# A change to a kernel

A Trainium2 kernel in raw Bass. Each change is traced through the code before it is run; then its result is given, and at the end why.

## The inputs

The reference program's inputs, by name, type and shape:

~~~text
L0_attn_x: float32 [16, 512, 256]
L0_attn_Wr: float32 [256, 256]
L0_attn_Wk: float32 [256, 256]
L0_attn_Wv: float32 [256, 256]
L0_attn_Wo: float32 [256, 256]
L0_attn_W1: float32 [1024, 256]
L0_attn_b1: float32 [1024]
L0_attn_W2: float32 [256, 1024]
L0_attn_b2: float32 [256]
L0_attn_ln1_g: float32 [256]
L0_attn_ln1_b: float32 [256]
L0_attn_ln2_g: float32 [256]
L0_attn_ln2_b: float32 [256]
L0_ffn_We: float32 [8, 256, 256]
L0_ffn_be: float32 [8, 256]
L0_ffn_Wg: float32 [256, 8]
L0_ffn_bg: float32 [8]
~~~

## The kernel

This version passes the check below. Parts that the changes do not touch are left out, as marked.

~~~python
from contextlib import ExitStack
import concourse.bass as bass
from concourse import mybir
F32 = mybir.dt.float32
F32R = mybir.dt.float32r
U32 = mybir.dt.uint32
ALU = mybir.AluOpType
ACT = mybir.ActivationFunctionType
P = 128
B, T, D, F, E = 16, 512, 256, 1024, 8
STEPS = 16
N = STEPS * B
CHUNKS = T // STEPS
TILES = N // P
DK = D // P
FK = F // P
RKV_TILES = 3 * DK
EPS = 1e-5
THRESHOLD = 2.0
DECAY = 0.9
COL_H1 = RKV_TILES * B
COL_H2 = COL_H1 + FK * B
COLS = COL_H2 + DK * B
LAG_X = -2
LAG_RKV = -1
LAG_Y = 1
LAG_S = 3
LAG_Z = 5
LAG_M = 6
LAG_F = 7
LIF_BEATS = CHUNKS + 4
FIRST_STEADY = LAG_F
UNROLL = 4
STEADY_TURNS = (CHUNKS - 1 + LAG_RKV + 1 - FIRST_STEADY) // UNROLL
FIRST_DRAIN = FIRST_STEADY + UNROLL * STEADY_TURNS
LAST_FULL = CHUNKS - 1 + LAG_Y
LAST_BEAT = CHUNKS - 1 + LAG_F
C_B1, C_B2, C_G1, C_BE1 = 0, FK, FK + DK, FK + 2 * DK
C_BG = C_BE1 + DK
C_IOTA = C_BG + TILES * E
C_ID = C_IOTA + E
C_G2 = C_ID + P
C_BE2 = C_G2 + D
C_BEXP = C_BE2 + D
C_ALL = C_BEXP + D
PIECE = DK * D
PIECE0 = DK * (D + E)
W1_PIECES = DK * F // PIECE
W2_PIECES = FK * D // PIECE
PIECES = W1_PIECES + W2_PIECES + E
RAW_SLOTS = 4
ROW_HH, ROW_LH, ROW_HL = 0, 32, 64
STACK = ROW_HL + E
STEADY = dict(y=(0, 1, 2, 3, 4), z_sum=5, spikes_h1=7, fin_sum=5,
              gate=(6, 7, 8, 9, 12, 13, 14, 14, 15, 16, 18, 20), add_e0=(18, 22),
              ln1_sum=7, ln1_stats=(8, 9), ln1_aggr=10, ln1_norm=13,
              ln2_stats=(11, 12), ln2_aggr=13, ln2_scale=(16, 17), ln2_add=19,
              ln3_stats=20, ln3_aggr=21, ln3_shift=24, x3_low=30,
              fin_stats=25, fin_aggr=26, fin_shift=28)
FILL = dict(z_sum=-1, y=(-1,) * 5, spikes_h1=-1, fin_sum=-1,
            gate=(4, 5, 6, 7, 9, 10, 10, 11, 12, 13, 17, 18), add_e0=(14, 15),
            ln1_sum=2, ln1_stats=(3, 4), ln1_aggr=5, ln1_norm=9,
            ln2_stats=(0, 1), ln2_aggr=2, ln2_scale=(6, 7), ln2_add=8,
            ln3_stats=9, ln3_aggr=10, ln3_shift=16, x3_low=31,
            fin_stats=25, fin_aggr=26, fin_shift=31)
DRAIN = dict(z_sum=-1, y=(-1,) * 5, spikes_h1=-1, fin_sum=-1,
             gate=(-1, 0, 1, 2, 3, 4, 5, 6, 6, 7, 12, 13), add_e0=(11, 12),
             ln1_sum=-1, ln1_stats=(-1, -1), ln1_aggr=-1, ln1_norm=4,
             ln2_stats=(0, 1), ln2_aggr=2, ln2_scale=(2, 5), ln2_add=8,
             ln3_stats=9, ln3_aggr=10, ln3_shift=14, x3_low=26,
             fin_stats=16, fin_aggr=17, fin_shift=22)
class Beat:
    def __init__(self, k, turn=None):
        self.k, self.turn = k, turn
    @property
    def edge(self):
        return self.turn is None and (self.k < FIRST_STEADY or self.k > LAST_FULL)
    @property
    def halves(self):
        return self.turn is None and self.k < LAG_Z
    def value(self, per, lag, add=0):
        n = per * (self.k - lag) + add
        return n if self.turn is None else self.turn * (UNROLL * per) + n
    def has(self, lag):
        return self.turn is not None or 0 <= self.k - lag < CHUNKS + (lag == LAG_X)
    def lif(self):
        return self.turn is not None or 0 <= self.k < LIF_BEATS
    def chunk(self, lag):
        return self.value(1, lag)
    def slot(self, lag, slots):
        return (self.k - lag) % slots
    def fills(self, add=0):
        if self.turn is not None:
            return self.turn * (UNROLL * 8) + 8 * self.k - 4 + add
        done = lambda lag: min(max(self.k - lag, 0), CHUNKS)
        return 3 * done(LAG_RKV) + 4 * done(LAG_Y) + done(LAG_S) + add
    def w2_fills(self):
        return self.fills(-4 if self.turn is not None or Beat(self.k - 1).has(LAG_Y) else 0)
    def loads(self, lag, slots):
        n = 16 * ((self.k - lag) // slots + 1)
        return n if self.turn is None else self.turn * (16 * UNROLL // slots) + n
def some(n):
    return not isinstance(n, int) or n > 0
def build(nc, x_T, x_tok, w_rkv, w_o, w_1, w_2, w_e0, w_e, consts, out):
    with ExitStack() as ctx:
        def sb(name, shape, dt=F32):
            return ctx.enter_context(nc.sbuf_tensor(name, shape, dt))
        def sem(name):
            return ctx.enter_context(nc.semaphore(name))
# ... lines 110 to 124 left out
        U = sb("U", [P, 2, STEPS, COLS])
        V = sb("V", [P, COLS])
# ... lines 127 to 136 left out
        s1 = sb("s1", [P, FK, N], F32R)
        z = sb("z", [P, DK, N])
        xb = sb("xb", [P, TILES, D])
        w = sb("w", [P, TILES, D])
        x3 = sb("x3", [P, TILES, D])
        x3_hi, x3_lo = sb("x3_hi", [P, 2, DK, N], F32R), sb("x3_lo", [P, 2, DK, N], F32R)
        term = sb("term", [P, RAW_SLOTS, PIECE0])
        psum_terms = sb("psum_terms", [P, TILES, D])
        acc = sb("acc", [P, 2, TILES, D])
        res = sb("res", [P, TILES, D])
        logit = sb("logit", [P, TILES, E])
        top = sb("top", [P, TILES, 8])
        top_at = sb("top_at", [P, TILES, 8], U32)
        top_atf = sb("top_atf", [P, TILES, 2])
# ... lines 151 to 161 left out
        ps_proj = ctx.enter_context(nc.psum_tensor("ps_proj", [P, 2, 2, N], F32))
        ps_attn = ctx.enter_context(nc.psum_tensor("ps_attn", [P, 2, 256], F32))
        ps_zx = ctx.enter_context(nc.psum_tensor("ps_zx", [P, 2, 256], F32))
        ps_e0 = ctx.enter_context(nc.psum_tensor("ps_e0", [P, TILES, 512], F32))
        ps_e = ctx.enter_context(nc.psum_tensor("ps_e", [P, 2, TILES, D], F32))
# ... lines 167 to 176 left out
        out_stored = sem("out_stored")
# ... lines 178 to 185 left out
        ln2_steps, ln3_steps = sem("ln2_steps"), sem("ln3_steps")
        x3T_done, x3_hi_ready, x3_lo_ready = sem("x3T_done"), sem("x3_hi_ready"), sem("x3_lo_ready")
        rstd_ready = [sem(f"rstd_ready{i}") for i in range(4)]
        e0_done, expert_done = sem("e0_done"), sem("expert_done")
        gate_steps, gexp_ready = sem("gate_steps"), sem("gexp_ready")
        gateT_done, gateT_ready, bias_done = sem("gateT_done"), sem("gateT_ready"), sem("bias_done")
        e0_added, term_ready, sum_steps = sem("e0_added"), sem("term_ready"), sem("sum_steps")
        fin_steps, x3_ready, res_ready = sem("fin_steps"), sem("x3_ready"), sem("res_ready")
        dve_waited, pool_waited = sem("dve_waited"), sem("pool_waited")
        Y_STEPS, LN1_STEPS, LN2_STEPS, LN3_STEPS, GATE_STEPS, FIN_STEPS, SUM_STEPS = 7, 7, 8, 5, 17, 6, 7
        GATES_DONE = 15
        def pieces_of(p):
            if p < W1_PIECES:
                s = slice(p * PIECE, (p + 1) * PIECE)
                return w_1[:, s], w1_hi[:, s], w1_lo[:, s], PIECE
            p -= W1_PIECES
            if p < W2_PIECES:
                s = slice(p * PIECE, (p + 1) * PIECE)
                return w_2[:, s], w2_hi[:, s], w2_lo[:, s], PIECE
            p -= W2_PIECES
            if p == 0:
                return w_e0, we0_hi[:, :], we0_lo[:, :], PIECE0
            return w_e[p - 1], we_hi[:, p - 1, :], we_lo[:, p - 1, :], PIECE
        def pieces_in(k):
            per = {-1: range(0, 4), 0: range(4, 8), 1: range(8, 11), 2: range(11, 14), 3: range(14, 16)}
            return per.get(k, range(0))
        def run_beats(eng, beat):
            for k in range(LAG_X, FIRST_STEADY):
                beat(Beat(k))
            with eng.Fori(0, STEADY_TURNS) as turn:
                for u in range(UNROLL):
                    beat(Beat(FIRST_STEADY + u, turn))
            for k in range(FIRST_DRAIN, LAST_BEAT + 1):
                beat(Beat(k))
        block = ctx.enter_context(nc.Block())
        @block.sync
        def _(sp):
            def load_xt(b):
                if some(b.value(1, LAG_X + 1)):
                    sp.wait_ge(x_lo_ready, b.value(1, LAG_X + 1))
                s = b.slot(LAG_X, 2)
                sp.dma_start(xt[:, s], x_T[b.chunk(LAG_X)]).then_inc(xt_loaded[s], 16)
            def beat(b):
                if b.has(LAG_X):
                    load_xt(b)
                if b.turn is None and b.k == LAG_X:
                    for f in range(3):
                        sp.dma_start(wrkv_raw[:, f, :], w_rkv[f]).then_inc(wrkv_loaded[f], 16)
                    sp.dma_start(cst[:], consts).then_inc(consts_loaded, 16)
                    sp.dma_start(wo[:], w_o).then_inc(wo_loaded, 16)
                if b.turn is None:
                    for p in pieces_in(b.k):
                        src, _, _, n = pieces_of(p)
                        if some(p - RAW_SLOTS + 1):
                            sp.wait_ge(split_lo, p - RAW_SLOTS + 1)
                        sp.dma_start(term[:, p % RAW_SLOTS, 0:n], src).then_inc(raw_loaded[p % RAW_SLOTS], 16)
                if b.has(LAG_Y - 1):
                    if some(b.value(LN1_STEPS, LAG_Y, 1)):
                        sp.wait_ge(ln1_steps, b.value(LN1_STEPS, LAG_Y, 1))
                    sp.dma_start(xa[:], x_tok[b.chunk(LAG_Y - 1)]).then_inc(xa_loaded, 16)
                if b.has(LAG_Z - 1):
                    if some(b.value(LN2_STEPS, LAG_Z, LN2_STEPS)):
                        sp.wait_ge(ln2_steps, b.value(LN2_STEPS, LAG_Z, LN2_STEPS))
                    sp.dma_start(xb[:], x_tok[b.chunk(LAG_Z - 1)]).then_inc(xb_loaded, 16)
            run_beats(sp, beat)
        @block.tensor
        def _(pe):
            def split_product(dst, parts):
                mm, n = None, 3 * len(parts)
                i = 0
                for a_hi, a_lo, b_hi, b_lo in parts:
                    for lhs, rhs in ((a_hi, b_hi), (a_lo, b_hi), (a_hi, b_lo)):
                        mm = pe.matmul(dst, lhs, rhs, start=(i == 0), stop=(i == n - 1))
                        i += 1
                return mm
            def proj_bank(b, fill):
                if some(b.fills(fill - 1)):
                    pe.wait_ge(proj_read, b.fills(fill - 1))
                base = b.fills() if b.turn is None else 0
                return (base + fill) % 2
# ... lines 266 to 272 left out
                    def cols(k):
                        c = k * D + e * P
                        return slice(c, c + P)
# ... lines 276 to 279 left out
            def attn(b):
                pe.wait_ge(y_steps, b.value(Y_STEPS, LAG_Y, Y_STEPS))
                if some(b.value(DK, LAG_Y)):
                    pe.wait_ge(x1_ready, b.value(DK, LAG_Y))
                if some(b.value(1, LAG_M)):
                    pe.wait_ge(gateT_ready, b.value(1, LAG_M))
                for j in range(TILES):
                    for k in range(DK):
                        mm = pe.matmul(ps_attn[:, j, :], y[:, k * N + j * P:k * N + (j + 1) * P],
                                       wo[:, k, :], start=(k == 0), stop=(k == DK - 1))
                mm.then_inc(attn_done, 1)
            def transpose4(dst, src_tile, done):
                for i in range(2):
                    for j in range(2):
                        mm = pe.transpose(dst[:, i, j * P:(j + 1) * P], src_tile(i, j), ident)
                mm.then_inc(done, 1)
            def w2(b, fill):
                bank = proj_bank(b, fill)
                pe.wait_ge(s1_ready, b.value(1, LAG_S, 1))
                for e in range(DK):
                    for ft in range(FK):
                        for part, wp in enumerate((w2_hi, w2_lo)):
                            c = ft * D + e * P
                            mm = pe.matmul(ps_proj[:, bank, e, :], wp[:, c:c + P], s1[:, ft, :],
                                           start=(ft == 0 and part == 0), stop=(ft == FK - 1 and part == 1))
                mm.then_inc(proj_filled, 1)
# ... lines 306 to 308 left out
                    def cols(k, e):
                        c = k * F + (2 * f + e) * P
                        return slice(c, c + P)
# ... lines 312 to 324 left out
            def x3_tile(b, lag, k, j):
                s = b.slot(lag, 2)
                return x3_hi[:, s, k, j * P:(j + 1) * P], x3_lo[:, s, k, j * P:(j + 1) * P]
            def expert0(b):
                pe.wait_ge(x3_lo_ready, b.value(1, LAG_M, 1))
                if some(b.value(2, LAG_M)):
                    pe.wait_ge(e0_added, b.value(2, LAG_M))
                for j in range(TILES):
                    mm = split_product(ps_e0[:, j, 0:D + E],
                                       [(*x3_tile(b, LAG_M, k, j), we0_hi[:, k * (D + E):(k + 1) * (D + E)],
                                         we0_lo[:, k * (D + E):(k + 1) * (D + E)]) for k in range(DK)])
                mm.then_inc(e0_done, 1)
            def expert(b, e):
                if some(b.value(E - 1, LAG_M, e - 2)):
                    pe.wait_ge(term_ready, b.value(E - 1, LAG_M, e - 2))
                bank = (b.slot(LAG_M, 2) * (E - 1) + e - 1) % 2
                for j in range(TILES):
                    mm = split_product(ps_e[:, bank, j, :],
                                       [(*x3_tile(b, LAG_M, k, j), we_hi[:, e - 1, k * D:(k + 1) * D],
                                         we_lo[:, e - 1, k * D:(k + 1) * D]) for k in range(DK)])
                mm.then_inc(expert_done, 1)
            def gates_T(b):
                pe.wait_ge(gate_steps, b.value(GATE_STEPS, LAG_M, GATE_STEPS))
                for j in range(TILES):
                    mm = pe.transpose(ps_attn[0:STACK, j, 0:P], gate_parts[:, j, :].bitcast(F32), ident)
                mm.then_inc(gateT_done, 1)
            def biases(b):
                pe.wait_ge(gateT_ready, b.value(1, LAG_M, 1))
                if b.has(LAG_Z):
                    pe.wait_ge(x3_lo_ready, b.value(1, LAG_Z, 1))
                if b.turn is None and b.k == LAG_M:
                    pe.wait_ge(bias_lo_ready, 1)
                for j in range(TILES):
                    mm = pe.matmul(ps_zx[:, j, :], gate_T[:, j, :], bias_stack[:], start=True, stop=True)
                mm.then_inc(bias_done, 1)
            def z_T(b):
                pe.wait_ge(z_ready, b.value(2, LAG_Z, 2))
                if b.has(LAG_F):
                    pe.wait_ge(fin_steps, b.value(FIN_STEPS, LAG_F, 1))
                transpose4(ps_zx, lambda j, k: z[:, k, j * P:(j + 1) * P], zT_done)
            def beat(b):
                edge = b.edge
                if b.has(LAG_Z) and edge and b.k < FIRST_STEADY:
                    z_T(b)
                if b.has(LAG_M) and b.k > LAG_M:
                    expert0(b)
                if b.has(LAG_Z) and edge and b.k > FIRST_STEADY:
                    z_T(b)
                if b.has(LAG_RKV) and not edge:
                    rkv(b, 0)
                if b.has(LAG_Y):
                    if b.turn is None and b.k == LAG_Y:
                        pe.wait_ge(wo_loaded, 16)
                        pe.wait_ge(consts_loaded, 16)
                    attn(b)
                if b.has(LAG_Z) and not edge:
                    z_T(b)
                if b.has(LAG_M) and b.k == LAG_M:
                    pe.wait_ge(split_lo, PIECES)
                    expert0(b)
                fill = 0
                if b.has(LAG_RKV):
                    for f in range(3):
                        if f or edge:
                            rkv(b, f)
                    fill += 3
                if b.has(LAG_S):
                    if b.turn is None and b.k == LAG_S:
                        pe.wait_ge(split_lo, W1_PIECES + W2_PIECES)
                    w2(b, fill)
                    fill += 1
                if b.has(LAG_Y):
                    pe.wait_ge(ln1_steps, b.value(LN1_STEPS, LAG_Y, LN1_STEPS))
                    transpose4(ps_attn, lambda k, j: x1n[:, j, k * P:(k + 1) * P], x1T_done)
                if b.has(LAG_M):
                    for e in (1, 2, 3):
                        expert(b, e)
                if b.has(LAG_Y):
                    if b.turn is None and b.k == LAG_Y:
                        pe.wait_ge(split_lo, W1_PIECES)
                    w1(b, fill)
                if b.has(LAG_M):
                    expert(b, 4)
                if b.has(LAG_Z):
                    pe.wait_ge(x3_ready, b.value(1, LAG_Z, 1))
                    transpose4(ps_zx, lambda k, j: x3[:, j, k * P:(k + 1) * P], x3T_done)
                if b.has(LAG_M):
                    gates_T(b)
                    for e in (5, 6, 7):
                        expert(b, e)
                    biases(b)
            run_beats(pe, beat)
        @block.scalar
        def _(act):
            def copy(out_, in_):
                return nc.scalar.activation(out_, in_, ACT.Identity)
            def to_lif(b, fill, col, tiles, bias):
# ... lines 422 to 425 left out
                if bias is None:
                    v = dst[:, :, col:col + tiles * B].rearrange("p t (g b) -> p g t b", b=B)
                    copy(v, ps_proj[:, bank, 0:tiles, :].rearrange("p g (t b) -> p g t b", b=B)).then_inc(proj_read, 1)
                    return
                for e in range(tiles):
                    last = nc.scalar.activation(dst[:, :, col + e * B:col + (e + 1) * B],
                                                ps_proj[:, bank, e, :].rearrange("p (t b) -> p t b", b=B),
                                                ACT.Identity, bias=cst[:, bias + e:bias + e + 1])
                last.then_inc(proj_read, 1)
            def read_x1(b):
                slot = b.slot(LAG_Y, 4)
# ... lines 437 to 443 left out
                        read_expert(b, 1)
                    for dst, done in ((x1_hi[:], x1_hi_ready), (x1[:, slot], x1_ready)):
                        nc.scalar.activation(dst[:, k, :], ps_attn[:, k, :], ACT.Identity,
                                             bias=cst[:, C_BE1 + k:C_BE1 + k + 1],
                                             scale=cst[:, C_G1 + k:C_G1 + k + 1]).then_inc(done, 1)
            def read_expert(b, e):
                slot = (e - 1) % RAW_SLOTS
                act.wait_ge(expert_done, b.value(E - 1, LAG_M, e))
                if e < RAW_SLOTS:
                    if some(b.value(SUM_STEPS, LAG_F, 1)):
                        act.wait_ge(sum_steps, b.value(SUM_STEPS, LAG_F, e + RAW_SLOTS - 1))
                elif e > RAW_SLOTS:
                    act.wait_ge(sum_steps, b.value(SUM_STEPS, LAG_M, max(e - RAW_SLOTS - 1, 1)))
                if e == 1:
                    act.wait_ge(gate_steps, b.value(GATE_STEPS, LAG_M, GATES_DONE))
                bank = (b.slot(LAG_M, 2) * (E - 1) + e - 1) % 2
                for j in range(TILES):
                    last = nc.scalar.activation(term[:, slot, j * D:(j + 1) * D], ps_e[:, bank, j, :],
                                                ACT.Identity, scale=gate[:, b.slot(LAG_M, 2), j, e:e + 1])
                last.then_inc(term_ready, 1)
            def split_x(b):
                act.wait_ge(xt_loaded[b.slot(LAG_X, 2)], b.loads(LAG_X, 2))
                if b.has(LAG_RKV):
                    act.wait_ge(proj_filled, b.fills(3))
                copy(x_hi[:], xt[:, b.slot(LAG_X, 2)]).then_inc(x_hi_ready, 1)
            def normalised(ln, dst, src):
                for j in range(TILES):
                    last = nc.scalar.activation(dst[:, j, :], src[:, j, :], ACT.Identity,
                                                bias=shift[ln][:, j:j + 1], scale=rstd[ln][:, j:j + 1])
                return last
            def norm_x3(b):
                act.wait_ge(ln3_steps, b.value(LN3_STEPS, LAG_Z, LN3_STEPS))
                if b.has(LAG_M):
                    act.wait_ge(e0_added, b.value(2, LAG_M, 2))
                if some(b.value(1, LAG_Z)):
                    act.wait_ge(x3T_done, b.value(1, LAG_Z))
                normalised(2, x3, w).then_inc(x3_ready, 1)
            def beat(b):
# ... lines 482 to 484 left out
                if b.has(LAG_RKV):
                    if b.has(LAG_Y):
                        act.wait_ge(y_steps, b.value(Y_STEPS, LAG_Y, Y_STEPS))
                    for f in range(3):
                        to_lif(b, f, 2 * f * B, 2, None)
                    fill += 3
                if b.has(LAG_M):
                    act.wait_ge(gate_steps, b.value(GATE_STEPS, LAG_M, 7))
                    nc.scalar.activation(gexp[:], gdiff[:], ACT.Exp).then_inc(gexp_ready, 1)
                if b.has(LAG_S):
# ... lines 495 to 523 left out
                if b.has(LAG_Z):
                    act.wait_ge(x3T_done, b.value(1, LAG_Z, 1))
                    if some(b.value(E - 1, LAG_Z + 2, E - 1)):
                        act.wait_ge(expert_done, b.value(E - 1, LAG_Z + 2, E - 1))
                    copy(x3_hi[:, b.slot(LAG_Z, 2)], ps_zx[:]).then_inc(x3_hi_ready, 1)
                if b.has(LAG_M):
                    act.wait_ge(gateT_done, b.value(1, LAG_M, 1))
# ... lines 531 to 542 left out
                if b.has(LAG_F):
                    act.wait_ge(fin_steps, b.value(FIN_STEPS, LAG_F, FIN_STEPS))
                    normalised(3, res, res).then_inc(res_ready, 1)
                    act.wait_ge(res_ready, b.value(1, LAG_F, 1))
                    act.dma_start(out[b.chunk(LAG_F)], res[:]).then_inc(out_stored, 16)
                if b.turn is None:
                    for p in pieces_in(b.k):
                        _, hi, _, n = pieces_of(p)
                        act.wait_ge(raw_loaded[p % RAW_SLOTS], 16 * (p // RAW_SLOTS + 1))
                        copy(hi, term[:, p % RAW_SLOTS, 0:n]).then_inc(split_hi, 1)
            run_beats(act, beat)
            act.wait_ge(out_stored, 16 * CHUNKS)
        @block.vector
        def _(dve):
            v = nc.vector
            def spikes_view(slot, tile, tiles):
                return U[:, slot, :, tile * B:(tile + tiles) * B]
# ... lines 560 to 563 left out
                def membrane(t):
                    if some(before + 2 * t):
                        dve.wait_ge(done, before + 2 * t)
                    v.scalar_tensor_tensor(out=U[:, s, t, c0:c1], in0=V[:, c0:c1], scalar=0.5,
                                           in1=U[:, s, t, c0:c1], op0=ALU.mult, op1=ALU.add).then_inc(done, 1)
                def reset(t):
                    dve.wait_ge(done, before + 2 * t + 1)
                    u = U[:, s, t, c0:c1]
                    v.scalar_tensor_tensor(out=V[:, c0:c1], in0=u, scalar=THRESHOLD, in1=u,
                                           op0=ALU.is_lt, op1=ALU.mult).then_inc(done, 1)
                return membrane, reset
            def after(sem_, per, lag, b, n):
                dve.wait_ge(sem_, b.value(per, lag, n))
            def plain(b):
                if b.turn is not None:
                    dve.sem_inc(dve_waited, 1)
            def z_sum(b, k):
                if k == 0:
                    if some(b.value(1, LAG_Z)):
                        dve.wait_ge(zT_done, b.value(1, LAG_Z))
                    dve.wait_ge(x1_ready, b.value(DK, LAG_Z, DK))
                s2 = U[:, (b.k - 1) % 2, :, COL_H2 + k * B:COL_H2 + (k + 1) * B]
                v.scalar_tensor_tensor(out=z[:, k, :].rearrange("p (t b) -> p t b", b=B), in0=s2,
                                       scalar=THRESHOLD,
                                       in1=x1[:, b.slot(LAG_Z, 4), k, :].rearrange("p (t b) -> p t b", b=B),
                                       op0=ALU.is_ge, op1=ALU.add).then_inc(z_ready, 1)
# ... lines 590 to 619 left out
            def bn_stats(ln, j, src, steps):
                v.bn_stats(stats[ln][:, j, :], src).then_inc(steps, 1)
            def bn_aggr(b, ln, steps, per, lag, done):
                after(steps, per, lag, b, done)
                plain(b)
                for j in range(TILES):
                    v.bn_aggr(mv[ln][:, j, :], stats[ln][:, j, :]).then_inc(steps, 1)
            def normalise(b, ln, dst, src, steps, lag):
                dve.wait_ge(rstd_ready[ln], b.value(2, lag, 2))
                for j in range(TILES):
                    v.tensor_scalar(dst[:, j, :], src[:, j, :], mv[ln][:, j, 0:1], rstd[ln][:, j:j + 1],
                                    ALU.subtract, ALU.mult).then_inc(steps, 1)
            def mean_shift(b, ln, steps, lag):
                dve.wait_ge(rstd_ready[ln], b.value(2, lag, 2))
                v.scalar_tensor_tensor(out=shift[ln][:], in0=mv[ln][:, :, 0], scalar=-1.0, in1=rstd[ln][:],
                                       op0=ALU.mult, op1=ALU.mult).then_inc(steps, 1)
            def ln1_sum(b):
                dve.wait_ge(attn_done, b.value(1, LAG_Y, 1))
                dve.wait_ge(xa_loaded, b.value(16, LAG_Y, 16))
                if some(b.value(1, LAG_Y)):
                    dve.wait_ge(x1T_done, b.value(1, LAG_Y))
                v.tensor_tensor(x1n[:], xa[:], ps_attn[:], ALU.add).then_inc(ln1_steps, 1)
            def ln2_scale(b, j):
                if j == 0 and some(b.value(1, LAG_Z)):
                    dve.wait_ge(x3_ready, b.value(1, LAG_Z))
                v.scalar_tensor_tensor(out=w[:, j, :], in0=ps_zx[:, j, :], scalar=mv[1][:, j, 0:1],
                                       in1=ln2_gain, op0=ALU.subtract, op1=ALU.mult).then_inc(ln2_steps, 1)
            def ln2_add(b, j):
                v.scalar_tensor_tensor(out=w[:, j, :], in0=w[:, j, :], scalar=rstd[1][:, j:j + 1],
                                       in1=xb[:, j, :], op0=ALU.mult, op1=ALU.add).then_inc(ln2_steps, 1)
            def x3_low(b):
                dve.wait_ge(x3_hi_ready, b.value(1, LAG_Z, 1))
                s = b.slot(LAG_Z, 2)
                if some(b.value(E - 1, LAG_Z + 2, E - 1)):
                    dve.wait_ge(expert_done, b.value(E - 1, LAG_Z + 2, E - 1))
                v.tensor_tensor(x3_lo[:, s], ps_zx[:], x3_hi[:, s].bitcast(F32),
                                ALU.subtract).then_inc(x3_lo_ready, 1)
            def gate_stage(b, step):
                gslot = b.slot(LAG_M, 2)
                chain = lambda n: after(gate_steps, GATE_STEPS, LAG_M, b, n)
                if step == 0:
                    dve.wait_ge(e0_done, b.value(1, LAG_M, 1))
                    v.tensor_tensor(logit[:], ps_e0[:, :, D:D + E],
                                    cst[:, C_BG:C_BG + TILES * E].rearrange("p (j e) -> p j e", e=E),
                                    ALU.add).then_inc(gate_steps, 1)
                if step == 1:
                    chain(1)
                    plain(b)
                    for j in range(TILES):
                        v.max(top[:, j, :], logit[:, j, :]).then_inc(gate_steps, 1)
                if step == 2:
                    chain(3)
# ... lines 672 to 680 left out
                if step == 4:
                    dve.wait_ge(gexp_ready, b.value(1, LAG_M, 1))
                    v.tensor_scalar(gden[:], gexp[:], 1.0, None, ALU.add).then_inc(gate_steps, 1)
                if step == 5:
                    chain(8)
# ... lines 686 to 689 left out
                if step in (7, 8):
                    chain(10)
                    if step == 7:
                        if some(b.value(E - 1, LAG_M + 2, E - 1)):
                            dve.wait_ge(term_ready, b.value(E - 1, LAG_M + 2, E - 1))
                        if some(b.value(1, LAG_M + 2, 1)):
                            dve.wait_ge(gateT_done, b.value(1, LAG_M + 2, 1))
# ... lines 697 to 700 left out
                if step == 9:
                    chain(14)
                    v.tensor_tensor(gate[:, gslot], gate[:, gslot], gate_b[:], ALU.add).then_inc(gate_steps, 1)
                if step == 10:
                    chain(GATES_DONE)
                    if some(b.value(1, LAG_M)):
                        dve.wait_ge(gateT_done, b.value(1, LAG_M))
                    for row in (ROW_HH, ROW_HL):
                        last = v.tensor_copy(gate_parts[:, :, row:row + E], gate[:, gslot])
                    last.then_inc(gate_steps, 1)
                if step == 11:
                    chain(GATES_DONE + 1)
                    v.tensor_tensor(gate_parts[:, :, ROW_LH:ROW_LH + E], gate[:, gslot],
                                    gate_parts[:, :, 0:E].bitcast(F32), ALU.subtract).then_inc(gate_steps, 1)
            def add_e0(b, j):
                if j == 0:
                    dve.wait_ge(gate_steps, b.value(GATE_STEPS, LAG_M, GATES_DONE))
                    if some(b.value(SUM_STEPS, LAG_M + 1)):
                        dve.wait_ge(sum_steps, b.value(SUM_STEPS, LAG_M + 1))
                v.scalar_tensor_tensor(out=acc[:, b.slot(LAG_M, 2), j, :], in0=ps_e0[:, j, 0:D],
                                       scalar=gate[:, b.slot(LAG_M, 2), j, 0:1], in1=x3[:, j, :],
                                       op0=ALU.mult, op1=ALU.add).then_inc(e0_added, 1)
            def fin_stage(b, step):
                chain = lambda n: after(fin_steps, FIN_STEPS, LAG_F, b, n)
                if step == 0:
                    dve.wait_ge(bias_done, b.value(1, LAG_F, 1))
                    dve.wait_ge(e0_added, b.value(2, LAG_F, 2))
                    v.tensor_tensor(acc[:, b.slot(LAG_F, 2)], acc[:, b.slot(LAG_F, 2)], ps_zx[:], ALU.add).then_inc(fin_steps, 1)
                if step == 1:
                    dve.wait_ge(sum_steps, b.value(SUM_STEPS, LAG_F, SUM_STEPS))
                    for j in range(TILES):
                        bn_stats(3, j, res[:, j, :], fin_steps)
                if step == 2:
                    bn_aggr(b, 3, fin_steps, FIN_STEPS, LAG_F, 3)
                if step == 3:
                    mean_shift(b, 3, fin_steps, LAG_F)
            def side(b, slot):
                at = STEADY if not b.edge else FILL if b.k < FIRST_STEADY else DRAIN
                if b.has(LAG_Z):
                    if slot == at["z_sum"]:
                        z_sum(b, 0)
                        z_sum(b, 1)
# ... lines 743 to 793 left out
                    for j in range(TILES):
                        if slot == at["add_e0"][j]:
                            add_e0(b, j)
                if b.has(LAG_Z) and slot == at["ln3_shift"]:
                    mean_shift(b, 2, ln3_steps, LAG_Z)
                if b.has(LAG_F):
                    if slot == at["fin_stats"]:
                        fin_stage(b, 1)
                    if slot == at["fin_aggr"]:
                        fin_stage(b, 2)
                if b.has(LAG_Z) and slot == at["x3_low"]:
                    x3_low(b)
                if b.has(LAG_F) and slot == at["fin_shift"]:
                    fin_stage(b, 3)
            def lif_columns(b):
                if b.turn is not None:
                    return 0, COLS
                has = [0 <= b.k - lag < CHUNKS for lag in (0, 2, 4)]
                edges = [0, COL_H1, COL_H2, COLS]
                return edges[has.index(True)], edges[3 - has[::-1].index(True)]
            def spikes_h1(b):
                if some(b.w2_fills()):
                    dve.wait_ge(proj_filled, b.w2_fills())
                v.tensor_scalar(s1[:].rearrange("p f (t b) -> p t f b", b=B),
                                U[:, (b.k - 1) % 2, :, COL_H1:COL_H2].rearrange("p t (f b) -> p t f b", b=B),
                                THRESHOLD, None, ALU.is_ge).then_inc(s1_ready, 1)
            def beat(b):
                if 0 < b.k <= LIF_BEATS:
                    dve.wait_ge(lif, b.value(2 * STEPS, 0))
                side(b, -1)
                if b.lif():
                    c0, c1 = lif_columns(b)
                    if some(b.fills()):
                        dve.wait_ge(proj_read, b.fills())
                    mid = (c0 + c1) // 2 if b.halves else c0
                    membrane, reset = lif_part(b, mid, c1, False)
                    if b.halves:
                        membrane_half, reset_half = lif_part(b, c0, mid, True)
                    for t in range(STEPS):
                        if b.halves:
                            membrane_half(t)
                        membrane(t)
                        side(b, 2 * t)
                        if b.halves:
                            reset_half(t)
                        reset(t)
                        side(b, 2 * t + 1)
                else:
                    for slot in range(2 * STEPS):
                        side(b, slot)
# ... lines 844 to 860 left out
        def _(pool):
            g = nc.gpsimd
            def plain(b):
                if b.turn is not None:
                    pool.sem_inc(pool_waited, 1)
            def reciprocal_std(b, ln, steps, per, lag, done):
                pool.wait_ge(steps, b.value(per, lag, done))
                plain(b)
                g.tensor_scalar(veps[ln][:], mv[ln][:, :, 1], EPS, None, ALU.add).then_inc(rstd_ready[ln], 1)
                pool.wait_ge(rstd_ready[ln], b.value(2, lag, 1))
                g.tensor_tensor(rstd[ln][:], veps[ln][:], neg_half[:], ALU.pow).then_inc(rstd_ready[ln], 1)
            def split_x(b):
                pool.wait_ge(x_hi_ready, b.value(1, LAG_X, 1))
                g.tensor_tensor(x_lo[:], xt[:, b.slot(LAG_X, 2)], x_hi[:].bitcast(F32),
                                ALU.subtract).then_inc(x_lo_ready, 1)
            def add_term(b, lag, e):
                pool.wait_ge(term_ready, b.value(E - 1, lag, e))
                if e == 2:
                    if some(b.value(SUM_STEPS, lag)):
                        pool.wait_ge(sum_steps, b.value(SUM_STEPS, lag))
                    first = term[:, 0, 0:PIECE]
                else:
                    pool.wait_ge(sum_steps, b.value(SUM_STEPS, lag, e - 2))
                    first = psum_terms[:].rearrange("p j d -> p (j d)")
                g.tensor_tensor(psum_terms[:].rearrange("p j d -> p (j d)"), first,
                                term[:, (e - 1) % RAW_SLOTS, 0:PIECE], ALU.add).then_inc(sum_steps, 1)
            def add_all(b):
                pool.wait_ge(sum_steps, b.value(SUM_STEPS, LAG_F, SUM_STEPS - 1))
                pool.wait_ge(fin_steps, b.value(FIN_STEPS, LAG_F, 1))
                if some(b.value(16, LAG_F)):
                    pool.wait_ge(out_stored, b.value(16, LAG_F))
                g.tensor_tensor(res[:], acc[:, b.slot(LAG_F, 2)], psum_terms[:], ALU.add).then_inc(sum_steps, 1)
            def add_bias(b):
                if b.turn is None:
                    pool.wait_ge(consts_loaded, 16)
                pool.wait_ge(xb_loaded, b.value(16, LAG_Z, 16))
                for j in range(TILES):
                    last = g.tensor_tensor(xb[:, j, :], xb[:, j, :], ln2_bias, ALU.add)
                last.then_inc(xb_ready, 1)
            def split_x1(b):
                for k in range(DK):
                    pool.wait_ge(x1_ready, b.value(DK, LAG_Y, k + 1))
                    g.tensor_tensor(x1_lo[:, k, :], x1[:, b.slot(LAG_Y, 4), k, :], x1_hi[:, k, :].bitcast(F32),
                                    ALU.subtract).then_inc(x1_lo_ready, 1)
            def beat(b):
                has_y, has_z, has_m, has_f = (b.has(lag) for lag in (LAG_Y, LAG_Z, LAG_M, LAG_F))
                if b.edge:
                    if has_z:
                        add_bias(b)
                    if has_f:
                        for e in (4, 5, 6, 7):
                            add_term(b, LAG_F, e)
                else:
                    add_bias(b)
                    add_term(b, LAG_F, 4)
                if has_y:
                    reciprocal_std(b, 0, ln1_steps, LN1_STEPS, LAG_Y, 5)
                if has_z:
                    reciprocal_std(b, 1, ln2_steps, LN2_STEPS, LAG_Z, 4)
                if b.edge:
                    if has_y:
                        split_x1(b)
                    if has_f:
                        add_all(b)
                else:
                    add_term(b, LAG_F, 5)
                    add_term(b, LAG_F, 6)
                    split_x1(b)
                    add_term(b, LAG_F, 7)
                    add_all(b)
                if has_z:
                    reciprocal_std(b, 2, ln3_steps, LN3_STEPS, LAG_Z, 4)
                if not b.edge:
                    add_term(b, LAG_M, 2)
                if has_f:
                    reciprocal_std(b, 3, fin_steps, FIN_STEPS, LAG_F, 5)
                if has_m:
                    if b.edge:
                        add_term(b, LAG_M, 2)
                    add_term(b, LAG_M, 3)
                if b.has(LAG_X):
                    split_x(b)
                if b.turn is None:
                    for p in pieces_in(b.k):
                        _, hi, lo, n = pieces_of(p)
                        pool.wait_ge(split_hi, p + 1)
                        g.tensor_tensor(lo, term[:, p % RAW_SLOTS, 0:n], hi.bitcast(F32),
                                        ALU.subtract).then_inc(split_lo, 1)
            g.memset(neg_half[:], -0.5).then_inc(pool_set, 1)
            pool.wait_ge(pool_set, 1)
            run_beats(pool, beat)
def kernel(**inputs):
# ... lines 953 to 968 left out
        wide(np.arange(E, dtype=np.float32)), np.eye(P, dtype=np.float32),
# ... lines 970 to 984 left out
    for name in arrays:
        arrays[name] = np.ascontiguousarray(arrays[name])
        args.append(nc.dram_tensor(name, arrays[name].shape, F32, kind="ExternalInput").ap())
    out = nc.dram_tensor("out", (CHUNKS, P, TILES, D), F32, kind="ExternalOutput").ap()
# ... lines 989 to 993 left out
~~~

## The check

Each version is built for the chip and then run in the instruction-level simulator with its race detector on. The run must end, and the outputs must be finite and agree with the reference within bounds. A version can fail by a data race, a semaphore race, a deadlock, NaN or inf, wrong values, a read of memory that it has not written, or a refusal by the build. The simulator fills memory that was never written with NaN and refuses most reads of bytes that still belong to an earlier tile.

## Change 1, to the kernel above

~~~diff
--- before.py
+++ after.py
@@ -49,6 +49,7 @@
 W2_PIECES = FK * D // PIECE
 PIECES = W1_PIECES + W2_PIECES + E
 RAW_SLOTS = 4
+TERM_SLOTS = E - 2
 ROW_HH, ROW_LH, ROW_HL = 0, 32, 64
 STACK = ROW_HL + E
 STEADY = dict(y=(0, 1, 2, 3, 4), z_sum=5, spikes_h1=7, fin_sum=5,
@@ -56,19 +57,19 @@
               ln1_sum=7, ln1_stats=(8, 9), ln1_aggr=10, ln1_norm=13,
               ln2_stats=(11, 12), ln2_aggr=13, ln2_scale=(16, 17), ln2_add=19,
               ln3_stats=20, ln3_aggr=21, ln3_shift=24, x3_low=30,
-              fin_stats=25, fin_aggr=26, fin_shift=28)
+              fin_add=24, fin_stats=25, fin_aggr=26, fin_shift=28)
 FILL = dict(z_sum=-1, y=(-1,) * 5, spikes_h1=-1, fin_sum=-1,
             gate=(4, 5, 6, 7, 9, 10, 10, 11, 12, 13, 17, 18), add_e0=(14, 15),
             ln1_sum=2, ln1_stats=(3, 4), ln1_aggr=5, ln1_norm=9,
             ln2_stats=(0, 1), ln2_aggr=2, ln2_scale=(6, 7), ln2_add=8,
             ln3_stats=9, ln3_aggr=10, ln3_shift=16, x3_low=31,
-            fin_stats=25, fin_aggr=26, fin_shift=31)
+            fin_add=24, fin_stats=25, fin_aggr=26, fin_shift=31)
 DRAIN = dict(z_sum=-1, y=(-1,) * 5, spikes_h1=-1, fin_sum=-1,
              gate=(-1, 0, 1, 2, 3, 4, 5, 6, 6, 7, 12, 13), add_e0=(11, 12),
              ln1_sum=-1, ln1_stats=(-1, -1), ln1_aggr=-1, ln1_norm=4,
              ln2_stats=(0, 1), ln2_aggr=2, ln2_scale=(2, 5), ln2_add=8,
              ln3_stats=9, ln3_aggr=10, ln3_shift=14, x3_low=26,
-             fin_stats=16, fin_aggr=17, fin_shift=22)
+             fin_add=15, fin_stats=16, fin_aggr=17, fin_shift=22)
 class Beat:
     def __init__(self, k, turn=None):
         self.k, self.turn = k, turn
@@ -140,8 +141,8 @@
         w = sb("w", [P, TILES, D])
         x3 = sb("x3", [P, TILES, D])
         x3_hi, x3_lo = sb("x3_hi", [P, 2, DK, N], F32R), sb("x3_lo", [P, 2, DK, N], F32R)
-        term = sb("term", [P, RAW_SLOTS, PIECE0])
-        psum_terms = sb("psum_terms", [P, TILES, D])
+        term = sb("term", [P, TERM_SLOTS, PIECE0])
+        odd_sum = sb("odd_sum", [P, 2, TILES, D])
         acc = sb("acc", [P, 2, TILES, D])
         res = sb("res", [P, TILES, D])
         logit = sb("logit", [P, TILES, E])
@@ -189,10 +190,12 @@
         e0_done, expert_done = sem("e0_done"), sem("expert_done")
         gate_steps, gexp_ready = sem("gate_steps"), sem("gexp_ready")
         gateT_done, gateT_ready, bias_done = sem("gateT_done"), sem("gateT_ready"), sem("bias_done")
-        e0_added, term_ready, sum_steps = sem("e0_added"), sem("term_ready"), sem("sum_steps")
+        e0_added, term_ready = sem("e0_added"), sem("term_ready")
+        even_added, odd_added = sem("even_added"), sem("odd_added")
         fin_steps, x3_ready, res_ready = sem("fin_steps"), sem("x3_ready"), sem("res_ready")
         dve_waited, pool_waited = sem("dve_waited"), sem("pool_waited")
-        Y_STEPS, LN1_STEPS, LN2_STEPS, LN3_STEPS, GATE_STEPS, FIN_STEPS, SUM_STEPS = 7, 7, 8, 5, 17, 6, 7
+        Y_STEPS, LN1_STEPS, LN2_STEPS, LN3_STEPS, GATE_STEPS, FIN_STEPS = 7, 7, 8, 5, 17, 7
+        ADDED = 16 * (E // 2 - 1)
         GATES_DONE = 15
         def pieces_of(p):
             if p < W1_PIECES:
@@ -447,18 +450,20 @@
                                              bias=cst[:, C_BE1 + k:C_BE1 + k + 1],
                                              scale=cst[:, C_G1 + k:C_G1 + k + 1]).then_inc(done, 1)
             def read_expert(b, e):
-                slot = (e - 1) % RAW_SLOTS
                 act.wait_ge(expert_done, b.value(E - 1, LAG_M, e))
-                if e < RAW_SLOTS:
-                    if some(b.value(SUM_STEPS, LAG_F, 1)):
-                        act.wait_ge(sum_steps, b.value(SUM_STEPS, LAG_F, e + RAW_SLOTS - 1))
-                elif e > RAW_SLOTS:
-                    act.wait_ge(sum_steps, b.value(SUM_STEPS, LAG_M, max(e - RAW_SLOTS - 1, 1)))
+                if e == 1:
+                    dst = odd_sum[:, b.slot(LAG_M, 2)].rearrange("p j d -> p (j d)")
+                    if some(b.value(FIN_STEPS, LAG_M + 1)):
+                        act.wait_ge(fin_steps, b.value(FIN_STEPS, LAG_M + 1))
+                else:
+                    dst = term[:, e - 2, 0:PIECE]
+                    if some(b.value(ADDED, LAG_M + 1, 16 * (e // 2))):
+                        act.wait_ge(odd_added if e % 2 else even_added, b.value(ADDED, LAG_M + 1, 16 * (e // 2)))
                 if e == 1:
                     act.wait_ge(gate_steps, b.value(GATE_STEPS, LAG_M, GATES_DONE))
                 bank = (b.slot(LAG_M, 2) * (E - 1) + e - 1) % 2
                 for j in range(TILES):
-                    last = nc.scalar.activation(term[:, slot, j * D:(j + 1) * D], ps_e[:, bank, j, :],
+                    last = nc.scalar.activation(dst[:, j * D:(j + 1) * D], ps_e[:, bank, j, :],
                                                 ACT.Identity, scale=gate[:, b.slot(LAG_M, 2), j, e:e + 1])
                 last.then_inc(term_ready, 1)
             def split_x(b):
@@ -715,8 +720,8 @@
             def add_e0(b, j):
                 if j == 0:
                     dve.wait_ge(gate_steps, b.value(GATE_STEPS, LAG_M, GATES_DONE))
-                    if some(b.value(SUM_STEPS, LAG_M + 1)):
-                        dve.wait_ge(sum_steps, b.value(SUM_STEPS, LAG_M + 1))
+                    if some(b.value(FIN_STEPS, LAG_M + 1)):
+                        dve.wait_ge(fin_steps, b.value(FIN_STEPS, LAG_M + 1))
                 v.scalar_tensor_tensor(out=acc[:, b.slot(LAG_M, 2), j, :], in0=ps_e0[:, j, 0:D],
                                        scalar=gate[:, b.slot(LAG_M, 2), j, 0:1], in1=x3[:, j, :],
                                        op0=ALU.mult, op1=ALU.add).then_inc(e0_added, 1)
@@ -724,15 +729,23 @@
                 chain = lambda n: after(fin_steps, FIN_STEPS, LAG_F, b, n)
                 if step == 0:
                     dve.wait_ge(bias_done, b.value(1, LAG_F, 1))
-                    dve.wait_ge(e0_added, b.value(2, LAG_F, 2))
-                    v.tensor_tensor(acc[:, b.slot(LAG_F, 2)], acc[:, b.slot(LAG_F, 2)], ps_zx[:], ALU.add).then_inc(fin_steps, 1)
+                    dve.wait_ge(term_ready, b.value(E - 1, LAG_F, E - 1))
+                    last_term = term[:, E - 3, 0:PIECE].rearrange("p (j d) -> p j d", j=TILES)
+                    v.tensor_tensor(last_term, last_term, ps_zx[:], ALU.add).then_inc(fin_steps, 1)
                 if step == 1:
-                    dve.wait_ge(sum_steps, b.value(SUM_STEPS, LAG_F, SUM_STEPS))
+                    dve.wait_ge(even_added, b.value(ADDED, LAG_F, ADDED))
+                    dve.wait_ge(odd_added, b.value(ADDED, LAG_F, ADDED))
+                    if some(b.value(16, LAG_F)):
+                        dve.wait_ge(out_stored, b.value(16, LAG_F))
+                    v.tensor_tensor(res[:], acc[:, b.slot(LAG_F, 2)], odd_sum[:, b.slot(LAG_F, 2)],
+                                    ALU.add).then_inc(fin_steps, 1)
+                if step == 2:
+                    chain(2)
                     for j in range(TILES):
                         bn_stats(3, j, res[:, j, :], fin_steps)
-                if step == 2:
-                    bn_aggr(b, 3, fin_steps, FIN_STEPS, LAG_F, 3)
                 if step == 3:
+                    bn_aggr(b, 3, fin_steps, FIN_STEPS, LAG_F, 4)
+                if step == 4:
                     mean_shift(b, 3, fin_steps, LAG_F)
             def side(b, slot):
                 at = STEADY if not b.edge else FILL if b.k < FIRST_STEADY else DRAIN
@@ -797,14 +810,16 @@
                 if b.has(LAG_Z) and slot == at["ln3_shift"]:
                     mean_shift(b, 2, ln3_steps, LAG_Z)
                 if b.has(LAG_F):
+                    if slot == at["fin_add"]:
+                        fin_stage(b, 1)
                     if slot == at["fin_stats"]:
-                        fin_stage(b, 1)
+                        fin_stage(b, 2)
                     if slot == at["fin_aggr"]:
-                        fin_stage(b, 2)
+                        fin_stage(b, 3)
                 if b.has(LAG_Z) and slot == at["x3_low"]:
                     x3_low(b)
                 if b.has(LAG_F) and slot == at["fin_shift"]:
-                    fin_stage(b, 3)
+                    fin_stage(b, 4)
             def lif_columns(b):
                 if b.turn is not None:
                     return 0, COLS
@@ -873,23 +888,24 @@
                 pool.wait_ge(x_hi_ready, b.value(1, LAG_X, 1))
                 g.tensor_tensor(x_lo[:], xt[:, b.slot(LAG_X, 2)], x_hi[:].bitcast(F32),
                                 ALU.subtract).then_inc(x_lo_ready, 1)
-            def add_term(b, lag, e):
+            def add_even(b, lag, e):
                 pool.wait_ge(term_ready, b.value(E - 1, lag, e))
                 if e == 2:
-                    if some(b.value(SUM_STEPS, lag)):
-                        pool.wait_ge(sum_steps, b.value(SUM_STEPS, lag))
-                    first = term[:, 0, 0:PIECE]
+                    pool.wait_ge(e0_added, b.value(2, lag, 2))
                 else:
-                    pool.wait_ge(sum_steps, b.value(SUM_STEPS, lag, e - 2))
-                    first = psum_terms[:].rearrange("p j d -> p (j d)")
-                g.tensor_tensor(psum_terms[:].rearrange("p j d -> p (j d)"), first,
-                                term[:, (e - 1) % RAW_SLOTS, 0:PIECE], ALU.add).then_inc(sum_steps, 1)
-            def add_all(b):
-                pool.wait_ge(sum_steps, b.value(SUM_STEPS, LAG_F, SUM_STEPS - 1))
-                pool.wait_ge(fin_steps, b.value(FIN_STEPS, LAG_F, 1))
-                if some(b.value(16, LAG_F)):
-                    pool.wait_ge(out_stored, b.value(16, LAG_F))
-                g.tensor_tensor(res[:], acc[:, b.slot(LAG_F, 2)], psum_terms[:], ALU.add).then_inc(sum_steps, 1)
+                    pool.wait_ge(even_added, b.value(ADDED, lag, 16 * (e // 2 - 1)))
+                plain(b)
+                g.dma_start(acc[:, b.slot(lag, 2)].rearrange("p j d -> p (j d)"), term[:, e - 2, 0:PIECE],
+                            accum_op=ALU.add).then_inc(even_added, 16)
+            def add_odd(b, lag, e):
+                pool.wait_ge(term_ready, b.value(E - 1, lag, e))
+                if e > 3:
+                    pool.wait_ge(odd_added, b.value(ADDED, lag, 16 * (e // 2 - 1)))
+                if e == E - 1:
+                    pool.wait_ge(fin_steps, b.value(FIN_STEPS, lag, 1))
+                plain(b)
+                g.dma_start(odd_sum[:, b.slot(lag, 2)].rearrange("p j d -> p (j d)"), term[:, e - 2, 0:PIECE],
+                            accum_op=ALU.add).then_inc(odd_added, 16)
             def add_bias(b):
                 if b.turn is None:
                     pool.wait_ge(consts_loaded, 16)
@@ -904,40 +920,29 @@
                                     ALU.subtract).then_inc(x1_lo_ready, 1)
             def beat(b):
                 has_y, has_z, has_m, has_f = (b.has(lag) for lag in (LAG_Y, LAG_Z, LAG_M, LAG_F))
-                if b.edge:
-                    if has_z:
-                        add_bias(b)
-                    if has_f:
-                        for e in (4, 5, 6, 7):
-                            add_term(b, LAG_F, e)
-                else:
+                if has_f:
+                    add_even(b, LAG_F, 4)
+                    add_odd(b, LAG_F, 5)
+                if has_z:
                     add_bias(b)
-                    add_term(b, LAG_F, 4)
                 if has_y:
                     reciprocal_std(b, 0, ln1_steps, LN1_STEPS, LAG_Y, 5)
+                if has_f:
+                    add_even(b, LAG_F, 6)
                 if has_z:
                     reciprocal_std(b, 1, ln2_steps, LN2_STEPS, LAG_Z, 4)
-                if b.edge:
-                    if has_y:
-                        split_x1(b)
-                    if has_f:
-                        add_all(b)
-                else:
-                    add_term(b, LAG_F, 5)
-                    add_term(b, LAG_F, 6)
+                if has_f:
+                    add_odd(b, LAG_F, 7)
+                if has_y:
                     split_x1(b)
-                    add_term(b, LAG_F, 7)
-                    add_all(b)
                 if has_z:
                     reciprocal_std(b, 2, ln3_steps, LN3_STEPS, LAG_Z, 4)
-                if not b.edge:
-                    add_term(b, LAG_M, 2)
+                if has_m:
+                    add_even(b, LAG_M, 2)
                 if has_f:
-                    reciprocal_std(b, 3, fin_steps, FIN_STEPS, LAG_F, 5)
+                    reciprocal_std(b, 3, fin_steps, FIN_STEPS, LAG_F, 6)
                 if has_m:
-                    if b.edge:
-                        add_term(b, LAG_M, 2)
-                    add_term(b, LAG_M, 3)
+                    add_odd(b, LAG_M, 3)
                 if b.has(LAG_X):
                     split_x(b)
                 if b.turn is None:
~~~

### Trace

1. Inventory of the diff.
 - `TERM_SLOTS = E - 2` = 6; each schedule gains `fin_add` (24, 24, 15).
 - `term` grows from 4 to 6 slots of 528 floats; `psum_terms` becomes `odd_sum [P, 2, TILES, D]`.
 - `sum_steps` becomes `even_added` and `odd_added`; `FIN_STEPS` goes 6 to 7; `ADDED` = 16 * 3 = 48 per chunk.
 - `read_expert`: expert 1 goes to `odd_sum`, experts 2..7 to `term` slots 0..5, with new waits.
 - `add_e0`: its wait moves to `fin_steps`.
 - `fin_stage`: step 0 adds `ps_zx` into term slot 5; new step 1 adds `acc` and `odd_sum` into `res`; the rest shift by one.
 - `side`: places the five stages.
 - Pool: `add_even` and `add_odd` are accumulating DMAs into `acc` and `odd_sum`; `add_all` goes.
 - Pool `beat`: new order for the adds.

2. Space. `term` goes from 4*528*4 = 8448 to 12672 bytes per partition, and the sums from 2048 to 4096. Growth is 6272 bytes; the total cannot be formed because allocations are left out.

3. Legality. An SBUF-to-SBUF float32 accumulate issued from GpSimd is the case the Trainium skill's DMA page assigns to SWDGE. Source and destination are both `[128, 512]` contiguous. In `fin_stage` step 0 the VectorE add has one PSUM input, `ps_zx`, and one SBUF input. Step 1 has two SBUF inputs starting at partition 0. No operand is out of place.

4. Do the `fin_steps` counts fit 7? Step 0 gives 1, step 1 gives 2, two `bn_stats` give 4, two `bn_aggr` give 6, `mean_shift` gives 7. `chain(2)`, the `bn_aggr` wait of 4 and Pool's `reciprocal_std(..., 6)` match.

5. Are the first bytes written before accumulation? `acc` slot: `add_e0` writes it, and `add_even` e=2 waits `e0_added` for both tiles. `odd_sum` slot: expert 1 writes it with `term_ready` value 1, and `add_odd` e=3 waits for value 3. ACT does these in count order. Both bases exist first.

6. Does `term` still collide with the raw weight pieces in slots 0..3? The first expert read is at beat 6. PE there waits `split_lo` for `PIECES`, the last split's completion, before `expert0`, and `read_expert` waits `expert_done`. Closed by `pe.wait_ge(split_lo, PIECES)`.

7. Term slots across chunks. At beat k, expert e of chunk k-6 overwrites slot e-2. The wait is 48*(k-7) + 16*(e//2). For k=7, e=2 it is `even_added` 16 (chunk 0's e=2 DMA); e=4 is 32; e=6 is 48; e=3, 5, 7 are `odd_added` 16, 32, 48. The thresholds name the right DMA, provided the semaphore counts only completed ones.

8. `acc` and `odd_sum` have two slots. At beat k their new writers wait `fin_steps` 7*(k-7), so chunk k-8, the slot's former owner, has passed all its stages. At k=8 that is 7, chunk 0 complete. No overlap there.

9. Slot 5 and `ps_zx`. Step 0 waits `bias_done` and `term_ready` 7 of its chunk, and `add_odd` e=7 waits `fin_steps` value 1. PE's `z_T` still waits `fin_steps` value 1. The in-place add is ordered on both sides. `res` is guarded by `out_stored` 16*(k-7), a wait that moved from Pool to VectorE, and `normalised(3, res, res)` waits for `fin_steps` 7.

10. Is each semaphore raised by one DMA at a time? Odd stream first. At beat 7 Pool issues e=5 after `odd_added` 16 and e=7 after 32. The next odd DMA is e=3 of chunk 1, which stands after `reciprocal_std(b, 3, fin_steps, ..., 6)`. `fin_steps` 6 follows VectorE's `dve.wait_ge(odd_added, ...ADDED)`, value 48. The e=7 DMA has landed before e=3 is issued, so this stream is ordered.

11. Even stream at beat 7. Pool issues e=4 of chunk 0 after 16 and e=6 after 32, taking the count to 48. Next is `add_even(b, LAG_M, 2)` for chunk 1, taking it to 64. Its waits are only `term_ready` (chunk 1, 2) and `pool.wait_ge(e0_added, b.value(2, lag, 2))`; its branch has no `even_added` wait. It also stands before `reciprocal_std(b, 3, ...)`. Does anything else order it after the e=6 completion?

12. Test each route.
 - Pool program order between e=6 and e=2: `reciprocal_std` 1 and 2, `add_odd` 7, `split_x1`. These wait on `ln2_steps`, `rstd_ready`, `term_ready`, `odd_added`, `fin_steps` value 1, `x1_ready` and `ln3_steps` value 4. None is an `even_added` wait.
 - `e0_added`: `add_e0` runs in STEADY slots 18 and 22, before `fin_add` at 24, where VectorE first waits `even_added` 48. Its own wait is `fin_steps` 7*(7-7) = 0, skipped or covering older chunks only. `ln3_stats` and `ln3_aggr` are at 20 and 21, also before 24. In DRAIN the slots are 11, 12, 9 and 10 before 15.
 - `term_ready` 2 of chunk 1: `read_expert` e=2 waits `even_added` 16, not 48. Only `read_expert` e=6 waits 48, and it comes after e=2 in the `term_ready` count.

13. Some ACT lines are left out, so could ACT wait for `fin_steps` 7 before reading expert 2? That wait precedes `normalised(3, ...)`. `fin_steps` 7 needs `rstd_ready[3]`, from Pool's `reciprocal_std` 3, which stands behind the e=2 DMA that needs `term_ready` 2. Such an order would be a cycle, so expert 2 must be read earlier. No printed line puts e=6's completion before e=2's issue.

14. Consequence. With e=6 of chunk 0 and e=2 of chunk 1 both in flight, `even_added` starts at 32 and can receive 32 single increments. The Trainium skill's DMA page says the engines finish independently and that two DMAs sharing one semaphore can meet a wait before the earlier one has landed. It asks for one semaphore per in-flight slot. `dve.wait_ge(even_added, b.value(ADDED, LAG_F, ADDED))` at 48, and ACT's wait before overwriting slot 4, can both be met by e=2's increments. The same pair recurs each beat from 7 while both chunks exist. Being on one GpSimd queue does not give completion order.

15. Is there a certain earlier failure? Deadlock: VectorE's step 0 needs expert 7 of the previous chunk, whose PE matmul precedes `biases` in the previous beat; no cycle is seen in printed lines. The even and odd chains target different buffers, so the accumulates do not overlap each other's bytes. The early read of `acc` by step 1 is the data side of step 14's fault; the ambiguous wait is its root and is present on every schedule. The forecast is a semaphore race on `even_added`.

Verdict before the run: it fails with a semaphore race (chance of passing: 10 in 100).

### Result

The version failed with a semaphore race.

~~~text
SemaphoreRace: DVE (I-6203) waits for semaphore $157 even_added >= 48, which can be met by Pool (I-8303) (incremented it to 48) and also by Pool (I-8346) (incremented it to 64): on hardware the wait may pass after either.
~~~

## Trying a fix

Steps 11 and 14 found this. I-8303 is chunk 0's e=6 DMA (48), I-8346 chunk 1's e=2 (64), and the DVE wait is `fin_stage` step 1's at 48. The `e == 2` branch must wait for the previous chunk's full count; step 10 clears `odd_added`.

~~~diff
--- before.py
+++ after.py
@@ -893,4 +893,6 @@
                 if e == 2:
                     pool.wait_ge(e0_added, b.value(2, lag, 2))
+                    if some(b.value(ADDED, lag)):
+                        pool.wait_ge(even_added, b.value(ADDED, lag))
                 else:
                     pool.wait_ge(even_added, b.value(ADDED, lag, 16 * (e // 2 - 1)))
~~~

At beat 7 the new wait is 48, so e=2 of chunk 1 is issued only after e=6 of chunk 0 has landed, and its increments follow those the DVE wait counts. At beat 6 the value is 0 and the wait is skipped. Pool issues e=6 earlier in the same beat, so no cycle arises, and no space is added. The remaining risk is a hidden fault in left-out lines or in the reordered Pool work. Chance of passing: 85 in 100.

The patched version passed the check.

The run confirms that the wait in the `e == 2` branch cures the fault; the patched version was not run on a chip. It gives up the overlap of expert 6's DMA with the next chunk's expert 2 DMA. "Must wait" in the cause is too strong: placing `add_even(b, LAG_M, 2)` after `reciprocal_std(b, 3, ...)`, as `add_odd(b, LAG_M, 3)` stands, would order it through `fin_steps`.

## Why change 1 failed

Where several DMAs raise one semaphore, an increment that a wait did not count is safe only when it is ordered after the wait or after the increments that the wait counted; the Trainium skill's DMA page gives the ground, since a DMA's engines finish independently. Before the change, `add_term` had `pool.wait_ge(sum_steps, b.value(SUM_STEPS, lag))` at `e == 2`; the change dropped its counterpart.

A chip could be harmed (not run): the add into `res` may read `acc` before expert 6 has landed, and ACT may overwrite its term early.

The trace in hindsight. The forecast of the trace was right, and by the real cause. Steps 11 and 12 decided it, and both hold. The counts recompute: `odd_added` thresholds 16, 32 and 48, seven `fin_steps`, growth of 6272 bytes.

Step 10's finding that the odd stream is already ordered follows from the code, and the patched version passed with that stream left as it was. Step 13 touched left-out ACT lines but argued from a cycle in the printed waits. Step 15 named the early `acc` read as the data side of the same fault; the patched version orders it.

To carry over. When several DMAs raise one semaphore, check for each wait on it that every increment the wait does not count, the next chunk's first DMA included, is ordered after the wait or after the increments that the wait counts. Queue order alone does not give completion order.
